# A change to a kernel

A Trainium2 kernel in raw Bass. Each change is traced through the code before it is run; then its result is given, and at the end why.

## The inputs

From the reference program:

~~~python
kernel_name = 'mk_recurrent_d1_jaxref_r8_4da4af'
~~~

The reference program's inputs, by name, type and shape:

~~~text
L0_attn_x: float32 [8, 512, 128]
L0_attn_Wkqv: float32 [4, 128, 384]
L0_attn_Wm1: float32 [4, 128, 256]
L0_attn_bm1: float32 [4, 256]
L0_attn_Wm2: float32 [4, 128, 128]
L0_attn_bm2: float32 [4, 128]
L0_attn_gn_g: float32 [4, 128]
L0_attn_gn_b: float32 [4, 128]
L0_attn_Wf1: float32 [4, 128, 256]
L0_attn_bf1: float32 [4, 256]
L0_attn_Wf2: float32 [4, 256, 128]
L0_attn_bf2: float32 [4, 128]
L0_attn_ln_g: float32 [4, 128]
L0_attn_ln_b: float32 [4, 128]
L0_ffn_gate_w: float32 [128, 8]
L0_ffn_w1: float32 [8, 128, 512]
L0_ffn_b1: float32 [8, 512]
L0_ffn_w2: float32 [8, 512, 128]
L0_ffn_b2: float32 [8, 128]
~~~

## The kernel

This version passes the check below. Parts that the changes do not touch are left out, as marked.

~~~python
import concourse.bass as bass
from concourse import mybir
from contextlib import ExitStack
def retention_moe_kernel(nc, x, Wkqv, Wm1, bm1, Wm2, bm2, gn_g, gn_b, Wf1, bf1, Wf2, bf2, ln_g, ln_b,
                         gate_w, w1, b1, w2, b2, row_floor, out):
    f32 = mybir.dt.float32
    f32r = mybir.dt.float32r
    i32 = mybir.dt.int32
    u32 = mybir.dt.uint32
    ALU = mybir.AluOpType
    ACT = mybir.ActivationFunctionType
    AX = mybir.AxisListType.X
    B, S, D = x.shape
    L = Wkqv.shape[0]
    E, FF = w1.shape[0], w1.shape[2]
    P = 128
    C = S // P
    KF = FF // P
    NT = B * C
# ... lines 20 to 31 stand in the diff
    with ctx:
        def sb(name, shape, dt=f32):
            return ctx.enter_context(nc.sbuf_tensor(name, shape, dt))
        def sem(name):
            return ctx.enter_context(nc.semaphore(name))
        pair = ctx.enter_context(nc.psum_tensor("pair", [P, 2, 512], f32))
        bank = {k: ctx.enter_context(nc.psum_tensor(f"bank{k}", [P, 512], f32)) for k in range(2, 8)}
        x_sb = sb("x_sb", [P, NT, D])
        xn = sb("xn", [P, NT, ROW])
        htok = sb("htok", [P, NT, H1])
        hT = sb("hT", [P, B, S])
        moe_w1 = sb("moe_w1", [P, E, FF + KF])
        moe_w2 = sb("moe_w2", [P, E, KF, D])
# ... lines 45 to 56 left out
        ident = sb("ident", [P, P])
        causal = sb("causal", [P, P])
        before = sb("before", [P, P])
# ... lines 60 to 76 left out
        zhat = sb("zhat", [P, 2, C, D])
# ... lines 78 to 107 left out
        wm1_sb = scratch[:, 3 * L * D:5 * L * D].rearrange("p (l f) -> p l f", l=L)
# ... lines 109 to 115 stand in the diff
        r_c = sb("r_c", [P, NT, E])
        r_oh = sb("r_oh", [P, NT, E])
        r_tot = sb("r_tot", [P, E, NT])
# ... lines 119 to 122 left out
        weight = sb("weight", [P, NT])
# ... lines 124 to 131 left out
        r_end = sb("r_end", [P, E])
        r_base = sb("r_base", [P, E])
        r_k = sb("r_k", [P, E, NT])
# ... lines 135 to 148 stand in the diff
        kqv_in, m1_in, rows_in, gate_in, floor_in = sem("kqv_in"), sem("m1_in"), sem("rows_in"), sem("gate_in"), sem("floor_in")
# ... lines 150 to 152 left out
        fill_made, filled_out = sem("fill_made"), sem("filled_out")
# ... lines 154 to 165 left out
        scattered = sem("scattered")
        pe_S, pe_q, pe_A, pe_u, pe_uT = sem("pe_S"), sem("pe_q"), sem("pe_A"), sem("pe_u"), sem("pe_uT")
        pe_g, pe_a, pe_w2, pe_gn, pe_f1 = sem("pe_g"), sem("pe_a"), sem("pe_w2"), sem("pe_gn"), sem("pe_f1")
        pe_z, pe_zT = sem("pe_z"), sem("pe_zT")
# ... lines 170 to 174 left out
        gn_done, y_done, G_done = sem("gn_done"), sem("y_done"), sem("G_done")
# ... lines 176 to 191 stand in the diff
            if not isinstance(v, int) or v > 0:
                eng.wait_ge(s, v)
# ... lines 194 to 199 left out
        def at(l, t, late, width, count):
# ... lines 201 to 204 left out
        LB = L * B
        LAG = 3
        PARTS = [("w", 0), ("f1", 0)] + [("w", l) for l in range(1, L)] + [("f1", l) for l in range(1, L)]
# ... lines 208 to 258 stand in the diff
                sp.dma_start(x_sb[:, b * C:(b + 1) * C, :],
# ... lines 260 to 262 left out
            sp.dma_start(wm1_sb, Wm1.rearrange("l p f -> p l f")).then_inc(m1_in, 16)
            for b in range(2, 6):
                load_x(b)
            sp.dma_start(gate_sb[:, :], gate_w).then_inc(gate_in, 16)
            load_x(6)
            load_x(7)
            for v, r in ((bm1.rearrange("l (k p) -> (l k) p", p=P), R_BM1), (bm2, R_BM2), (gn_g, R_GG),
                         (gn_b, R_GB), (bf1.rearrange("l (k p) -> (l k) p", p=P), R_BF1), (bf2, R_BF2),
                         (ln_g, R_LG), (ln_b, R_LB)):
                sp.dma_start(rows[r:r + v.shape[0], :], v).then_inc(rows_in, 16)
            sp.dma_start(all_f1[:, :, :], Wf1.rearrange("l p f -> p l f")).then_inc(f1_in, 16)
            sp.dma_start(floor_sb[:, :], row_floor).then_inc(floor_in, 16)
            sp.dma_start(b1_rows[:, :], b1.rearrange("e (k p) -> (e k) p", p=P)).then_inc(bias1_in, 16)
            sp.dma_start(all_w2[:, :, :], Wm2.rearrange("l p d -> p l d")).then_inc(w2_in, 16)
            sp.dma_start(all_f2[:, :, :, :].rearrange("p l k d -> p (l k) d"),
# ... lines 278 to 290 stand in the diff
            sp.wait_ge(filled_out, 32)
            sp.wait_ge(part_made, parts_made("w", L - 1))
            sp.dma_start(moe_w2[:, :, :, :].rearrange("p e k d -> p (e k) d"),
                         w2.rearrange("e (k p) d -> p (e k) d", p=P)).then_inc(experts_in, 16)
            sp.wait_ge(scattered, 16 * NT)
# ... lines 296 to 332 stand in the diff
            pool.memset(half_neg[:, :], -0.5).then_inc(const_made, 1)
            pool.memset(mean_of[:, :], 1.0 / D).then_inc(const_made, 1)
            pool.wait_ge(const_made, 1)
            pool.affine_select(out=ident[:, :], in_=ones[:, 0:P], compare_op=ALU.is_equal, fill=0.0, base=0,
                               pattern=[[-1, P]], channel_multiplier=1).then_inc(const_made, 1)
            pool.affine_select(out=causal[:, :], in_=ones[:, 0:P], compare_op=ALU.is_ge, fill=0.0, base=0,
                               pattern=[[1, P]], channel_multiplier=-1).then_inc(const_made, 1)
# ... lines 340 to 350 stand in the diff
            pool.iota(tile_at[:, :], pattern=[[1, TILES]], base=0, channel_multiplier=0,
                      allow_small_or_imprecise_dtypes=True).then_inc(ids_made, 1)
            pool.iota(filled[:, :], pattern=[[P, NT]], base=0, channel_multiplier=0,
# ... lines 354 to 381 left out
            def scatter(l, t, place):
                if not (l == 0 and t in SCATTERS):
                    return
                start = sum(sum(SCATTERS[k]) for k in SCATTERS if k < t) + sum(SCATTERS[t][:place])
# ... lines 386 to 411 stand in the diff
                    pool.wait_ge(hg_done, n + 1)
                    pool.tensor_tensor(htok[:, b * C:(b + 1) * C, 0:D], zhat[:, b % 2, :, :],
                                       all_lb[:, li, :].unsqueeze(1).broadcast_to([P, C, D]), ALU.add)\
# ... lines 415 to 417 left out
                if first and t == B - 1:
# ... lines 419 to 428 stand in the diff
                scatter(l, t, 1)
                if w := at(l, t, 2, B, LB):
                    ln_pow(w[0], w[1])
# ... lines 432 to 473 stand in the diff
            for t in range(LAG):
                step(L, t)
        @block.scalar
        def _(act):
            act.dma_start(wkqv_sb, Wkqv.rearrange("l p f -> p l f")).then_inc(kqv_in, 16)
            for b in range(B + 1):
                if b < B:
                    act.wait_ge(x_shift, b + 1)
                    for c in range(C - 1):
                        k = b * C + c
                        last = act.activation(xn[:, k, 0:D], x_sb[:, k, :], ACT.Identity, bias=x_nb[:, k:k + 1],
                                              scale=x_rs[:, k:k + 1])
# ... lines 486 to 489 left out
                if 1 <= b <= L:
                    act.wait_ge(pe_wT, b)
# ... lines 492 to 504 stand in the diff
                    n, b, li = w
# ... lines 506 to 508 left out
                    act.activation(th_sb[:, :], bank[3][:, :], ACT.Tanh, bias=all_par[:, li, GATE_B:GATE_B + 1],
                                   scale=0.5).then_inc(th_done, 1)
                    act.activation(gg_sb[:, :], bank[3][:, :], ACT.Identity, bias=all_par[:, li, GATE_B:GATE_B + 1],
                                   scale=0.5).then_inc(gg_done, 1)
            def layernorm(l, t):
                if w := at(l, t, 3, B, LB):
                    n, b, _ = w
                    act.wait_ge(z_half, n + 1)
                    for c in range(C // 2, C):
                        last = act.activation(zhat[:, b % 2, c, :], bank[7][:, c * D:(c + 1) * D], ACT.Identity,
# ... lines 519 to 534 stand in the diff
                    act.activation(q_sb[:, :], pair[:, 0, :], ACT.Copy).then_inc(q_done, 1)
            def step(l, t):
                first = l == 0
                ends = l == L
# ... lines 539 to 554 left out
                if w := at(l, t, 2, B, LB):
                    if w[0] == 0:
                        act.wait_ge(fb_done, 1)
                    for i, k in enumerate(halves(l, t)):
                        act.wait_ge(pe_f1, w[0] * 2 + i + 1)
# ... lines 560 to 577 stand in the diff
                    act.activation(uT_h[:, :], bank[2][:, :], ACT.Copy).then_inc(uT_done, 1)
                if first and 1 <= t < B - 1:
                    queries(l, t + 1)
                if w := at(l, t, 1, B, LB):
# ... lines 582 to 588 stand in the diff
        def _(dve):
            loaded = {}
# ... lines 591 to 602 left out
            def ln_shifts(k, b):
                dve.wait_ge(ln_rstd, k + 1)
                dve.scalar_tensor_tensor(ln_nb[:, b % 2, :], ln_mv[:, b % 2, :, 0], -1.0, ln_rs[:, b % 2, :],
                                         ALU.mult, ALU.mult).then_inc(ln_shift, 1)
# ... lines 607 to 654 left out
            def gelu_bias():
# ... lines 656 to 658 left out
                dve.tensor_copy(moe_w1[:, :, FF:FF + KF], bank[7][:, 2 * L:2 * L + E * KF]
                                .rearrange("p (e k) -> p e k", k=KF)).then_inc(fb_done, 1)
# ... lines 661 to 681 left out
            def expert_weight():
# ... lines 683 to 689 stand in the diff
                dve.wait_ge(pe_prefix, 1)
# ... lines 691 to 710 left out
            def find_experts():
# ... lines 712 to 714 left out
                dve.tensor_scalar(tile_e[:, :], tile_ef[:, :], float(E - 1), None, ALU.min).then_inc(route_done, 1)
            u_pair = pair[:, :, 0:2 * H1].rearrange("p k (c w) -> p k c w", c=2)
# ... lines 717 to 739 stand in the diff
                dve.tensor_tensor(y, y, over_c(all_lb), ALU.mult).then_inc(e_last, 1)
# ... lines 741 to 753 stand in the diff
                    dve.tensor_tensor(uT_l[:, :], bank[2][:, :], uT_h[:, :], ALU.subtract).then_inc(uT_split, 1)
            def gn_moments(l, t):
                if w := at(l, t, 1, B, LB):
# ... lines 757 to 760 left out
                    dve.scalar_tensor_tensor(gn_nv[:, :], gn_m[:, 0:1], gn_m[:, 0:1], gn_m[:, 1:2],
                                             ALU.mult, ALU.subtract).then_inc(gn_chain, 1)
                    dve.wait_ge(gn_chain, n * 4 + 2)
                    dve.tensor_scalar(gn_ve[:, :], gn_nv[:, :], -1.0, EPS, ALU.mult, ALU.add).then_inc(gn_var, 1)
            def step(l, t):
                first = l == 0
                ends = l == L
                if w := at(l, t, 0, B, LB):
                    n, b, _ = w
                    dve.wait_ge(pe_S, n + 1)
                    dve.tensor_copy(S_sb[:, 0, :], pair[:, 1, 0:H1]).then_inc(S_part, 1)
# ... lines 772 to 808 left out
                if w := at(l, t, 0, B, LB):
# ... lines 810 to 822 left out
                    dve.tensor_tensor(u_sb[:, :, :].rearrange("p (k c) d -> p k c d", k=2), u_pair[:, :, :, 0:D],
                                      rs3[:, :].rearrange("p (k c) -> p k c", k=2).unsqueeze(3)
                                      .broadcast_to([P, 2, C // 2, D]), ALU.mult).then_inc(u_done, 1)
# ... lines 826 to 844 left out
                if first and t == 2:
# ... lines 846 to 861 stand in the diff
                if w := at(l, t, 1, B, LB):
# ... lines 863 to 869 left out
                    dve.scalar_tensor_tensor(gn_bi[:, :], gn_d[:, :], gn_sc[:, :], all_par[:, li, GN_B:GN_B + 1],
# ... lines 871 to 885 stand in the diff
                    need(dve, htok_done, n - 1)
                    dve.wait_ge(ln_shift, n + 1)
                    for c in range(C // 2):
# ... lines 889 to 924 stand in the diff
        def _(pe):
            mm = nc.tensor.matmul
# ... lines 927 to 933 left out
            def products(l):
# ... lines 935 to 938 left out
                mm(dst[:, D:3 * D], src[:, 2 * D:3 * D], wm1_sb[:, l, :], start=True, stop=True).then_inc(pe_prod, 1)
# ... lines 940 to 950 left out
            for b in range(B):
# ... lines 952 to 971 left out
                if b == B - 1:
                    pe.wait_ge(rows_in, 16 * 8)
                    pe.transpose(bank[6][:, 0:NROWS], rows[:, :], ident[0:NROWS, 0:NROWS]).then_inc(pe_rows, 1)
            pe.wait_ge(col_made, 2)
            pe.wait_ge(prod_done, L)
# ... lines 977 to 1019 stand in the diff
                mm(dst[:, :], weights[:, 0, cols], low[:, :], start=False, stop=True).then_inc(done, 1)
            def gelu_first(l, t, i):
                if w := at(l, t, 2, B, LB):
# ... lines 1023 to 1029 stand in the diff
                        pe.wait_ge(y_done, n + 1)
                    need(pe, G_done, 2 * n)
# ... lines 1032 to 1039 stand in the diff
                    else:
# ... lines 1041 to 1047 stand in the diff
                        last = pe.transpose(bank[7][:, c * P:(c + 1) * P], zhat[:, b % 2, c, :], ident[:, :])
                    last.then_inc(pe_zT, 1)
            def u_by_feature(l, t):
                if w := at(l, t, 0, B, LB):
# ... lines 1052 to 1054 left out
                    for c in range(C):
                        last = pe.transpose(bank[2][:, c * P:(c + 1) * P], u_sb[:, c, :], ident[:, :])
                    last.then_inc(pe_uT, 1)
# ... lines 1058 to 1064 stand in the diff
                    pe.wait_ge(G_done, 2 * n + 2)
# ... lines 1066 to 1071 left out
            def means(l, t):
                if w := at(l, t, 1, B, LB):
# ... lines 1074 to 1077 left out
                    mm(bank[3][:, 0:2], mean_of[:, :], gs[:, :], start=True, stop=True).then_inc(pe_gn, 1)
            def step(l, t):
# ... lines 1080 to 1142 left out
                if w := at(l, t, 1, B, LB):
# ... lines 1144 to 1148 left out
                    mm(bank[6][:, :], all_w2[:, li, :], gg_sb[:, :], start=True, stop=True).then_inc(pe_w2, 1)
# ... lines 1150 to 1158 left out
                tile_back(l, t, LATE)
# ... lines 1160 to 1166 stand in the diff
                    pe.wait_ge(route_done, 1)
# ... lines 1168 to 1182 left out
    B, S, D = inputs['L0_attn_x'].shape
# ... lines 1184 to 1190 left out
~~~

## The check

Each version is built for the chip and then run in the instruction-level simulator with its race detector on. The run must end, and the outputs must be finite and agree with the reference within bounds. A version can fail by a data race, a semaphore race, a deadlock, NaN or inf, wrong values, a read of memory that it has not written, or a refusal by the build. The simulator fills memory that was never written with NaN and refuses most reads of bytes that still belong to an earlier tile. The race detector takes semaphore waits and drains, with what follows from them, as order. Queue order serves between TensorE's matmuls and transposes, except in the row-tile case below; on another engine it does not order a compute instruction's write after an earlier compute instruction's read, whatever the distance. It also counts as data races, when nothing orders them, two engines on one PSUM bank and 32-partition quadrant, reads included; two matmuls from different row tiles of one tiling mode into one bank and quadrant; and two Pool instructions in which different Q7 cores both read or both write the same 16 partitions, the cores being counted from each operand's start partition. A wait on an engine's compute instruction covers its earlier compute instructions. Most reads of SBUF or PSUM bytes last written under another tensor's name are refused, padding included.

## Change 1, to the kernel above

~~~diff
--- before.py
+++ after.py
@@ -20,12 +20,13 @@
     TOK = B * S
     SLOT_TILES = (TOK + E * (P - 1)) // P
     H1 = D + 1
-    ROW = D + 2
+    ROW = D + 3
     EPS = 1e-5
     TILE_LAG = 2
-    TURN_TILES = SLOT_TILES // (L - 1)
-    TILES = SLOT_TILES + TILE_LAG
-    assert D == P and SLOT_TILES % (L - 1) == 0 and KF == C and B == 2 * L and TURN_TILES == 13
+    TILES = SLOT_TILES
+    TURNS = TILES + TILE_LAG
+    RING = 5
+    assert D == P and KF == C and B == 2 * L and TILES == 39
     x_slots = nc.dram_tensor("x_slots", [TILES * P, ROW], f32, kind="Internal").ap()
     y_rows = nc.dram_tensor("y_rows", [TOK + TILES * P, D], f32, kind="Internal").ap()
     ctx = ExitStack()
@@ -109,7 +110,7 @@
         wT_sb = [scratch[:, (5 * L + 3 * i) * D:(5 * L + 3 * i + 3) * D] for i in range(2)]
         fill = scratch[:, (5 * L + 6) * D:(5 * L + 6) * D + H1]
         b1_rows = sb("b1_rows", [E * KF, P])
-        fill_id = sb("fill_id", [P, TILES], i32)
+        fill_info = sb("fill_info", [P, TILES, 2])
         TE = NT * E
         r_lg = sb("r_lg", [P, NT, E])
         r_a = sb("r_a", [P, NT, E])
@@ -135,14 +136,12 @@
         r_te = sb("r_te", [P, TILES, E])
         tile_ef = sb("tile_ef", [P, TILES])
         tile_e = sb("tile_e", [P, TILES], i32)
-        xt = [sb(f"xt{i}", [P, ROW]) for i in range(5)]
-        yt = [sb(f"yt{i}", [P, D]) for i in range(5)]
-        tile_ids = [sb(f"tile_ids{i}", [P, 1], i32) for i in range(5)]
-        slot_ids = sb("slot_ids", [P, TILES], i32)
+        xt = [sb(f"xt{i}", [P, D]) for i in range(RING)]
+        yt = [sb(f"yt{i}", [P, D]) for i in range(RING)]
+        slot_info = sb("slot_info", [P, TILES, 2])
         xtT = sb("xtT", [P, P])
-        w1_t = [sb(f"w1_t{i}", [P, FF + KF]) for i in range(5)]
+        w1_t = [sb(f"w1_t{i}", [P, FF + KF]) for i in range(RING)]
         h_T = sb("h_T", [P, FF])
-        half_w = sb("half_w", [P, NT])
         y_tok = moe_w1[:, :, :].rearrange("p e f -> p (e f)")[:, 0:B * S].rearrange("p (b s) -> p b s", b=B)
         th_y = xn
         x_in = [sem(f"x_in{b}") for b in range(B)]
@@ -176,16 +175,15 @@
         z_half, part_made = sem("z_half"), sem("part_made")
         uT_split, y_high, y_split = sem("uT_split"), sem("y_high"), sem("y_split")
         z_done, hg_done, htok_done, hT_done = sem("z_done"), sem("hg_done"), sem("htok_done"), sem("hT_done")
-        xt_in = [sem(f"xt_in{i}") for i in range(5)]
-        yt_out = [sem(f"yt_out{i}") for i in range(5)]
-        yt_zeroed = sem("yt_zeroed")
-        ids_in, ids_set = sem("ids_in"), sem("ids_set")
-        w1_in = [sem(f"w1_in{i}") for i in range(5)]
+        xt_in = [sem(f"xt_in{i}") for i in range(RING)]
+        yt_out = [sem(f"yt_out{i}") for i in range(RING)]
+        info_in, yt_weighed = sem("info_in"), sem("yt_weighed")
+        w1_in = [sem(f"w1_in{i}") for i in range(RING)]
         pe_xt, xtT_done, pe_h, h_done = sem("pe_xt"), sem("xtT_done"), sem("pe_h"), sem("h_done")
         pe_y, yt_done = sem("pe_y"), sem("yt_done")
         y_in = [sem(f"y_in{b}") for b in range(B)]
-        e_half, e_th, e_silu, e_weighed = sem("e_half"), sem("e_th"), sem("e_silu"), sem("e_weighed")
-        e_s, e_last, dve_out, pool_out = sem("e_s"), sem("e_last"), sem("dve_out"), sem("pool_out")
+        half_set, e_th, e_silu = sem("half_set"), sem("e_th"), sem("e_silu")
+        e_s, e_last, dve_out = sem("e_s"), sem("e_last"), sem("dve_out")
         out_done = sem("out_done")
         block = ctx.enter_context(nc.Block())
         def need(eng, s, v):
@@ -208,51 +206,31 @@
         def parts_made(what, l):
             return 2 * (PARTS.index((what, l)) + 1)
         EARLY, LATE = range(2)
-        FIRST_TURNS = [(B - 1, EARLY), (B - 1, LATE)]
-        TURNS = [[LATE] if t in (0, 3, 5) else [EARLY, LATE] for t in range(B)]
-        assert sum(map(len, TURNS)) == TURN_TILES and EARLY not in TURNS[0]
+        PLACES = [(s, place) for s in range(B - 1, LB) for place in (EARLY, LATE)
+                  if not (place == EARLY and s in (B, B + 7, B + 14))][:TURNS]
+        assert len(PLACES) == TURNS
         def turn(l, t, place):
-            if isinstance(l, int) and (l == 0 or l >= L):
-                if l == 0 and (t, place) in FIRST_TURNS:
-                    j = FIRST_TURNS.index((t, place))
-                    return j, TURN_TILES - TILE_LAG + j
-                return None
-            if place not in TURNS[t]:
-                return None
-            k = sum(map(len, TURNS[:t])) + TURNS[t].index(place)
-            return (l - 1) * TURN_TILES + TILE_LAG + k, k
+            at_ = (l * B + t, place)
+            return PLACES.index(at_) if at_ in PLACES else None
         def turns_before(l, t, place):
-            if l == 0:
-                return sum(at < (t, place) for at in FIRST_TURNS)
-            if isinstance(l, int) and l >= L:
-                return TILES
-            k = sum(map(len, TURNS[:t])) + sum(p < place for p in TURNS[t])
-            return (l - 1) * TURN_TILES + TILE_LAG + k
+            return sum(p < (l * B + t, place) for p in PLACES)
+        def turned(count):
+            return min(count, TILES)
         def parted(l, t):
-            return turn(l, t, EARLY) is not None and not (l == 0)
+            return turn(l, t, EARLY) is not None and l > 0
         def parted_steps(l, t):
-            early = [k for k in range(B) if EARLY in TURNS[k]]
-            return (l - 1) * len(early) + early.index(t) + 1
+            return sum(parted(k // B, k % B) for k in range(l * B + t + 1))
         def halves(l, t):
             return (0, 1) if parted(l, t) else (1, 0)
-        def first_turns(j):
-            return isinstance(j, int) and j < TILE_LAG
-        def buffer_of(k):
-            return k % 4 if k < 12 else 4
-        FIRST_BUFFERS = [buffer_of(TURN_TILES - TILE_LAG + j) for j in range(TILE_LAG)]
-        def used_before(l, k):
-            return (l - 1) * (3 if k < 12 else 1) + (k // 4 if k < 12 else 0)
-        def loaded_before(l, k):
-            if l == 0:
-                return 0
-            return used_before(l, k) + (1 if buffer_of(k) in FIRST_BUFFERS else 0)
+        def ring(i):
+            return i % RING
+        def rounds(i):
+            return i // RING
         LAST_B = B - 1
-        ORDER = [LAST_B] + list(range(B - 1))
-        DVE_OUT = [0, 1, LAST_B, 5, 6]
-        POOL_OUT = [2, 3, 4]
-        assert sorted(DVE_OUT + POOL_OUT) == list(range(B))
-        def nth(order, b):
-            return order.index(b) + 1
+        LAST_LAYER = LB - B
+        TANH_AT = {LB - 2: (0, 1, 2), LB - 1: (3, 4, 5), LB: (6, 7)}
+        SILU_AT = {LB - 2: (0, 1, 2), LB - 1: (3, 4, 5), LB: (6, 7)}
+        OUT_AT = {LB - 1: (0, 1, 2), LB: (3,), LB + 1: (4, 5), LB + 2: (6,)}
         @block.sync
         def _(sp):
             def load_x(b):
@@ -278,13 +256,12 @@
                          Wf2.rearrange("l (k p) d -> p (l k) d", p=P)).then_inc(f2_in, 16)
             sp.dma_start(all_lg[:, :, :], ln_g.partition_broadcast(P)).then_inc(ln_in, 16)
             sp.dma_start(all_lb[:, :, :], ln_b.partition_broadcast(P)).then_inc(ln_in, 16)
-            sp.wait_ge(fill_made, 2)
+            sp.wait_ge(fill_made, 3)
             slots = x_slots.rearrange("(t p) w -> p t w", p=P)
             sp.dma_start(slots[:, :, 0:H1],
                          fill.unsqueeze(1).broadcast_to([P, TILES, H1])).then_inc(filled_out, 16)
-            with nc.allow_non_contiguous_dma(reason="one word a slot"):
-                sp.dma_start(slots[:, :, H1:ROW].rearrange("p t w -> p (t w)"),
-                             fill_id[:, :].bitcast(f32)).then_inc(filled_out, 16)
+            with nc.allow_non_contiguous_dma(reason="two words a slot"):
+                sp.dma_start(slots[:, :, H1:ROW], fill_info[:, :, :]).then_inc(filled_out, 16)
             sp.dma_start(moe_w1[:, :, 0:FF], w1.rearrange("e p f -> p e f")).then_inc(experts_in, 16)
             sp.dma_start(moe_b2[:, :, :], b2.partition_broadcast(P)).then_inc(experts_in, 16)
             sp.wait_ge(prod_done, L)
@@ -296,37 +273,37 @@
             sp.wait_ge(experts_in, 48)
             sp.wait_ge(fb_done, 1)
             sp.wait_ge(route_done, 1)
-            def load_tile(j, k):
-                need(sp, pe_xt, j - TILE_LAG + 1 if j >= TILE_LAG else 0)
-                q = buffer_of(k)
-                sp.dma_start(xt[q][:, :], x_slots[bass.ds(j * P, P), :]).then_inc(xt_in[q], 16)
-                e = sp.value_load(tile_e[0:1, bass.ds(j, 1)], min_val=0, max_val=E - 1)
+            def load_tile(j):
+                need(sp, pe_xt, j - RING + 1)
+                need(sp, h_done, j - RING + 1)
+                q = ring(j)
+                sp.dma_start(xt[q][:, :], x_slots[j * P:(j + 1) * P, 0:D]).then_inc(xt_in[q], 16)
+                e = sp.value_load(tile_e[0:1, j:j + 1], min_val=0, max_val=E - 1)
                 sp.dma_start(w1_t[q][:, :], moe_w1[:, bass.ds(e, 1), :].rearrange("p a f -> p (a f)"))\
                     .then_inc(w1_in[q], 16)
-            for j in range(TILE_LAG):
-                load_tile(j, TURN_TILES - TILE_LAG + j)
-            with nc.allow_non_contiguous_dma(reason="one word a slot"):
-                sp.dma_start(slot_ids[:, :].bitcast(f32), slots[:, :, H1:ROW].rearrange("p t w -> p (t w)"))\
-                    .then_inc(ids_in, 16)
-            for l in range(1, L):
-                for k in range(TURN_TILES):
-                    load_tile((l - 1) * TURN_TILES + TILE_LAG + k, k)
-            for q in range(5):
-                sp.wait_ge(yt_out[q], 16 * (1 + used_before(L, q if q < 4 else 12)))
-            for q in range(5):
-                k = q + 8 if q < 4 else 12
-                sp.wait_ge(w1_in[q], 16 * (loaded_before(L - 1, k) + 1))
-            for b in ORDER:
+            for j in range(3):
+                load_tile(j)
+            with nc.allow_non_contiguous_dma(reason="two words a slot"):
+                sp.dma_start(slot_info[:, :, :], slots[:, :, H1:ROW]).then_inc(info_in, 16)
+            for j in range(3, TILES):
+                load_tile(j)
+            for q in range(RING):
+                last = max(i for i in range(TILES) if ring(i) == q)
+                sp.wait_ge(yt_out[q], 16 * (rounds(last) + 1))
+                sp.wait_ge(w1_in[q], 16 * (rounds(last) + 1))
+            for b in range(B):
                 sp.dma_start(y_tok[:, b, :].rearrange("p (c d) -> p c d", c=C),
                              y_rows[b * S:(b + 1) * S, :].rearrange("(c p) d -> p c d", p=P)).then_inc(y_in[b], 16)
-            for b in (0, 1, LAST_B, 2, 3, 5, 4, 6):
-                if b in DVE_OUT:
-                    sp.wait_ge(dve_out, nth(DVE_OUT, b))
-                else:
-                    sp.wait_ge(pool_out, nth(POOL_OUT, b))
+            for b in range(B - 1):
+                sp.wait_ge(dve_out, b + 1)
                 sp.dma_start(out[b].rearrange("(c p) d -> p c d", p=P),
                              y_tok[:, b, :].rearrange("p (c d) -> p c d", c=C)).then_inc(out_done, 16)
-            sp.wait_ge(out_done, 16 * B)
+            for i in range(2):
+                sp.wait_ge(dve_out, B + i)
+                half = slice(i * S // 2, (i + 1) * S // 2)
+                sp.dma_start(out[LAST_B, half].rearrange("(c p) d -> p c d", p=P),
+                             y_tok[:, LAST_B, half].rearrange("p (c d) -> p c d", c=C // 2)).then_inc(out_done, 16)
+            sp.wait_ge(out_done, 16 * (B + 1))
         @block.gpsimd
         def _(pool):
             pool.memset(ones[:, :], 1.0).then_inc(const_made, 1)
@@ -340,11 +317,12 @@
             pool.affine_select(out=before[:, :], in_=ones[:, 0:P], compare_op=ALU.is_gt, fill=0.0, base=0,
                                pattern=[[1, P]], channel_multiplier=-1).then_inc(const_made, 1)
             pool.memset(fill, 0.0).then_inc(fill_made, 1)
-            pool.iota(fill_id[:, :], pattern=[[P, TILES]], base=TOK, channel_multiplier=1)\
+            pool.memset(fill_info[:, :, 1], 0.0).then_inc(fill_made, 1)
+            pool.iota(fill_info[:, :, 0].bitcast(i32), pattern=[[P, TILES]], base=TOK, channel_multiplier=1)\
                 .then_inc(fill_made, 1)
             pool.memset(xn[:, :, D:H1], 1.0).then_inc(col_made, 1)
             pool.memset(htok[:, :, D:H1], 1.0).then_inc(col_made, 1)
-            pool.iota(xn[:, :, H1:ROW].rearrange("p t w -> p (t w)").bitcast(i32), pattern=[[P, NT]],
+            pool.iota(xn[:, :, H1].bitcast(i32), pattern=[[P, NT]],
                       base=0, channel_multiplier=1).then_inc(ids_made, 1)
             pool.iota(iota_e[:, :], pattern=[[1, E]], base=-E, channel_multiplier=0,
                       allow_small_or_imprecise_dtypes=True).then_inc(ids_made, 1)
@@ -386,26 +364,19 @@
                 if start == 0 and SCATTERS[t][place]:
                     pool.wait_ge(slots_found, 1)
                     pool.wait_ge(filled_out, 32)
+                    pool.wait_ge(half_set, 1)
                 for k in range(start, start + SCATTERS[t][place]):
                     pool.indirect_dma_start(x_slots[:, :], bass.IndirectOffsetOnAxis(ap=pos[:, k:k + 1], axis=0),
                                             xn[:, k, :], None).then_inc(scattered, 16)
-            def weigh(b):
-                pool.wait_ge(e_silu, nth(ORDER, b))
-                y = y_tok[:, b, :].rearrange("p (c d) -> p c d", c=C)
-                pool.tensor_tensor(y, y, half_w[:, b * C:(b + 1) * C].unsqueeze(2).broadcast_to([P, C, D]),
-                                   ALU.mult).then_inc(e_weighed, 1)
-            def add_x(b):
-                pool.wait_ge(e_s, b + 1)
-                pool.tensor_tensor(y_tok[:, b, :], y_tok[:, b, :],
-                                   x_sb[:, b * C:(b + 1) * C, :].rearrange("p c d -> p (c d)"), ALU.add)\
-                    .then_inc(pool_out, 1)
             def step(l, t):
                 first = l == 0
-                ends = l == L
                 w = at(l, t, 3, B, LB)
                 if w and w[0] != LB - 1:
                     n, b, li = w
-                    pool.wait_ge(pe_zT, n + 1)
+                    if n < LAST_LAYER:
+                        pool.wait_ge(pe_zT, n + 1)
+                    else:
+                        pool.wait_ge(z_done, n + 1)
                     pool.tensor_tensor(zhat[:, b % 2, :, :], zhat[:, b % 2, :, :],
                                        all_lg[:, li, :].unsqueeze(1).broadcast_to([P, C, D]), ALU.mult)\
                         .then_inc(hg_done, 1)
@@ -419,10 +390,6 @@
                     for k in range(1, L - 1):
                         split_f1(k)
                 tile_rows(l, t, LATE)
-                if ends and t == 1:
-                    weigh(2)
-                if first and t == 1:
-                    first_rows()
                 if w := at(l, t, 1, B, LB):
                     pool.wait_ge(gn_var, w[0] + 1)
                     pool.tensor_tensor(gn_rs[:, :], gn_ve[:, :], half_neg[:, 0:1], ALU.pow).then_inc(gn_rstd, 1)
@@ -432,42 +399,26 @@
                 if first and t == B - 1:
                     split_f1(L - 1)
                 scatter(l, t, 2)
-                if ends and t == 0:
-                    for b in (LAST_B, 0, 1):
-                        weigh(b)
-                if ends and t == 1:
-                    for b in (3, 4, 5, 6):
-                        weigh(b)
-                if ends and t == 2:
-                    for b in POOL_OUT:
-                        add_x(b)
             def tile_rows(l, t, place):
-                w = turn(l, t, place)
-                if w is None or first_turns(w[0]):
+                j = turn(l, t, place)
+                if j is None or j < TILE_LAG:
                     return
-                j, k = w
-                q = buffer_of(k)
-                pool.wait_ge(yt_out[q], 16 * (1 + used_before(l, k)))
-                pool.tensor_copy(tile_ids[q][:, :], slot_ids[:, bass.ds(j - TILE_LAG, 1)]).then_inc(ids_set, 1)
-                pool.wait_ge(ids_set, j - TILE_LAG + 1)
-                pool.wait_ge(yt_done, j - TILE_LAG + 1)
-                pool.indirect_dma_start(y_rows[:, :], bass.IndirectOffsetOnAxis(ap=tile_ids[q][:, :], axis=0),
-                                        yt[q][:, :], None).then_inc(yt_out[q], 16)
-            def first_rows():
-                for q in range(5):
-                    pool.memset(yt[q][:, :], 0.0).then_inc(yt_zeroed, 1)
-                    pool.tensor_copy(tile_ids[q][:, :], fill_id[:, q:q + 1]).then_inc(yt_zeroed, 1)
-                pool.wait_ge(yt_zeroed, 10)
-                for q in range(5):
-                    pool.indirect_dma_start(y_rows[:, :], bass.IndirectOffsetOnAxis(ap=tile_ids[q][:, :], axis=0),
-                                            yt[q][:, :], None).then_inc(yt_out[q], 16)
+                i = j - TILE_LAG
+                if i == 0:
+                    pool.wait_ge(info_in, 16)
+                pool.wait_ge(yt_done, i + 1)
+                pool.tensor_scalar(yt[ring(i)][:, :], yt[ring(i)][:, :], slot_info[:, i, 1:2], None, ALU.mult)\
+                    .then_inc(yt_weighed, 1)
+                pool.wait_ge(yt_weighed, i + 1)
+                pool.indirect_dma_start(y_rows[:, :],
+                                        bass.IndirectOffsetOnAxis(ap=slot_info[:, i, 0:1].bitcast(i32), axis=0),
+                                        yt[ring(i)][:, :], None).then_inc(yt_out[ring(i)], 16)
             for t in range(B):
                 step(0, t)
                 if t == 0:
                     split_f1(0)
                     for l in range(1, L):
                         split_w(l)
-            pool.wait_ge(ids_in, 16)
             for l in range(1, L):
                 for t in range(B):
                     step(l, t)
@@ -492,13 +443,14 @@
                     need(act, pe_prod, b - 2)
                     act.activation(wT_sb[(b - 1) % 2], bank[2 + (b - 1) % 2][:, 0:3 * D], ACT.Copy)\
                         .then_inc(wT_done, 1)
-            def tile_gelu(w):
-                if w is not None and not (isinstance(w[0], int) and w[0] < 1):
-                    j, k = w
-                    act.wait_ge(pe_h, j)
-                    for i in range(KF):
-                        last = act.activation(h_T[:, i * P:(i + 1) * P], bank[5][:, i * P:(i + 1) * P], ACT.Gelu,
-                                              bias=w1_t[buffer_of((k - 1) % TURN_TILES)][:, FF + i:FF + i + 1])
+            def tile_gelu(j):
+                if j is not None and 1 <= j <= TILES:
+                    i = j - 1
+                    act.wait_ge(pe_h, i + 1)
+                    need(act, pe_y, i)
+                    for k in range(KF):
+                        last = act.activation(h_T[:, k * P:(k + 1) * P], bank[5][:, k * P:(k + 1) * P], ACT.Gelu,
+                                              bias=w1_t[ring(i)][:, FF + k:FF + k + 1])
                     last.then_inc(h_done, 1)
             def gate(l, t):
                 if w := at(l, t, 1, B, LB):
@@ -519,16 +471,13 @@
                                               bias=ln_nb[:, b % 2, c:c + 1], scale=ln_rs[:, b % 2, c:c + 1])
                     last.then_inc(z_done, 1)
             def late_turn_before(l, t):
-                if EARLY in TURNS[t] or l == 0 or l >= L:
+                if turn(l, t, EARLY) is not None or l * B + t == 0:
                     return None
-                return turn(l, t - 1, LATE) if t else ((l - 1) * TURN_TILES + TILE_LAG - 1, TURN_TILES - 1)
+                return turn(l, t - 1, LATE) if t else turn(l - 1, B - 1, LATE)
             def tanh_y(b):
                 act.wait_ge(y_in[b], 16)
-                for c in range(C):
-                    k = b * C + c
-                    last = act.activation(th_y[:, k, 0:D], y_tok[:, b, c * D:(c + 1) * D], ACT.Tanh,
-                                          scale=half_w[:, k:k + 1])
-                last.then_inc(e_th, 1)
+                act.activation(th_y[:, b * C:(b + 1) * C, 0:D], y_tok[:, b, :].rearrange("p (c d) -> p c d", c=C),
+                               ACT.Tanh).then_inc(e_th, 1)
             def queries(l, t):
                 if w := at(l, t, 0, B, LB):
                     act.wait_ge(pe_q, w[0] + 1)
@@ -560,18 +509,15 @@
                         act.activation(G_sb[:, k, :], bank[3 + k][:, :], ACT.Gelu,
                                        bias=all_par[:, w[2], F_B + k:F_B + k + 1]).then_inc(G_done, 1)
                 w = at(l, t, 3, B, LB)
-                if w and w[0] != LB - 1:
+                if w and w[0] < LAST_LAYER:
                     n, b, li = w
                     act.wait_ge(pe_zT, n + 1)
                     act.activation(hT[:, b, :], bank[7][:, :], ACT.Identity, bias=all_par[:, li, LN_B:LN_B + 1],
                                    scale=all_par[:, li, LN_G:LN_G + 1]).then_inc(hT_done, 1)
-                if ends and t == 0:
-                    act.wait_ge(e_half, 1)
-                    act.wait_ge(scattered, 16 * NT)
-                    for b in ORDER[:3]:
-                        tanh_y(b)
-                if ends and t == 1:
-                    for b in ORDER[3:]:
+                if l * B + t in TANH_AT:
+                    if l * B + t == LB - 2:
+                        act.wait_ge(scattered, 16 * NT)
+                    for b in TANH_AT[l * B + t]:
                         tanh_y(b)
                 if w := at(l, t, 0, B, LB):
                     act.wait_ge(pe_uT, w[0] + 1)
@@ -582,7 +528,7 @@
                     act.wait_ge(gn_affine, w[0] + 1)
                     act.activation(y_sb[:, :], bank[6][:, :], ACT.Identity, bias=gn_bi[:, :],
                                    scale=gn_sc[:, :]).then_inc(gn_done, 1)
-                if EARLY in TURNS[(t + 1) % B]:
+                if turn(l + (t + 1) // B, (t + 1) % B, EARLY) is not None:
                     tile_gelu(turn(l, t, LATE))
             steps(act, step, L, B, LAG)
         @block.vector
@@ -683,7 +629,7 @@
                 dve.wait_ge(r_exp, 1)
                 chain(dve.tensor_reduce(r_sum[:, :], r_a[:, :, :], AX, ALU.add))
                 chain(dve.reciprocal(weight[:, :], r_sum[:, :]))
-                dve.tensor_scalar(half_w[:, :], weight[:, :], 0.5, None, ALU.mult).then_inc(e_half, 1)
+                dve.tensor_scalar(xn[:, :, H1 + 1], weight[:, :], 0.5, None, ALU.mult).then_inc(half_set, 1)
             prefix = bank[5][:, 0:TE].rearrange("p (t e) -> p t e", e=E)
             total = bank[5][:, TE:2 * TE].rearrange("p (t e) -> p t e", e=E)
             def count_tokens():
@@ -717,23 +663,23 @@
             def tokens(v, b):
                 return v[:, b * C:(b + 1) * C, 0:D]
             def silu_y(b):
-                dve.wait_ge(e_th, nth(ORDER, b))
+                dve.wait_ge(e_th, b + 1)
                 y = y_tok[:, b, :].rearrange("p (c d) -> p c d", c=C)
                 dve.scalar_tensor_tensor(y, tokens(th_y, b), 1.0, y, ALU.add, ALU.mult).then_inc(e_silu, 1)
-            def times_s(b):
-                dve.wait_ge(e_weighed, nth(ORDER, b))
-                if b > 4:
+            def outputs(bs):
+                for b in bs:
+                    dve.wait_ge(e_silu, b + 1)
                     dve.wait_ge(htok_done, LB - B + b + 1)
-                y = y_tok[:, b, :].rearrange("p (c d) -> p c d", c=C)
-                dve.tensor_tensor(y, y, tokens(htok, b), ALU.mult).then_inc(e_s, 1)
-            def add_x(b):
-                dve.wait_ge(e_s, b + 1)
-                y = y_tok[:, b, :].rearrange("p (c d) -> p c d", c=C)
-                dve.tensor_tensor(y, y, tokens(x_sb, b), ALU.add).then_inc(dve_out, 1)
+                    y = y_tok[:, b, :].rearrange("p (c d) -> p c d", c=C)
+                    dve.tensor_tensor(y, y, tokens(htok, b), ALU.mult).then_inc(e_s, 1)
+                for b in bs:
+                    dve.wait_ge(e_s, b + 1)
+                    y = y_tok[:, b, :].rearrange("p (c d) -> p c d", c=C)
+                    dve.tensor_tensor(y, y, tokens(x_sb, b), ALU.add).then_inc(dve_out, 1)
             def prepare_last():
                 y = y_tok[:, LAST_B, :].rearrange("p (c d) -> p c d", c=C)
                 over_c = lambda v: v[:, L - 1, :].unsqueeze(1).broadcast_to([P, C, D])
-                dve.wait_ge(e_weighed, 1)
+                dve.wait_ge(e_silu, B)
                 dve.wait_ge(ln_in, 32)
                 dve.tensor_tensor(tokens(th_y, LAST_B), y, over_c(all_lg), ALU.mult).then_inc(e_last, 1)
                 dve.wait_ge(e_last, 1)
@@ -741,13 +687,15 @@
                 dve.wait_ge(e_last, 2)
                 dve.tensor_tensor(y, y, tokens(x_sb, LAST_B), ALU.add).then_inc(e_last, 1)
             def finish_last():
-                y = y_tok[:, LAST_B, :].rearrange("p (c d) -> p c d", c=C)
-                g = tokens(th_y, LAST_B)
-                dve.wait_ge(z_done, LB)
-                dve.wait_ge(e_last, 3)
-                dve.tensor_tensor(g, zhat[:, LAST_B % 2, :, :], g, ALU.mult).then_inc(e_last, 1)
-                dve.wait_ge(e_last, 4)
-                dve.tensor_tensor(y, y, g, ALU.add).then_inc(dve_out, 1)
+                for i in range(2):
+                    half = slice(i * C // 2, (i + 1) * C // 2)
+                    y = y_tok[:, LAST_B, :].rearrange("p (c d) -> p c d", c=C)[:, half, :]
+                    g = tokens(th_y, LAST_B)[:, half, :]
+                    dve.wait_ge((z_half, z_done)[i], LB)
+                    dve.wait_ge(e_last, 3 + i)
+                    dve.tensor_tensor(g, zhat[:, LAST_B % 2, half, :], g, ALU.mult).then_inc(e_last, 1)
+                    dve.wait_ge(e_last, 4 + i)
+                    dve.tensor_tensor(y, y, g, ALU.add).then_inc(dve_out, 1)
             def split_u(l, t):
                 if w := at(l, t, 0, B, LB):
                     dve.wait_ge(uT_done, w[0] + 1)
@@ -846,16 +794,13 @@
                     find_slots()
                 if first and t == 3:
                     find_experts()
-                if ends and t == 1:
-                    prepare_last()
-                    for b in (0, 1):
-                        times_s(b)
-                        add_x(b)
-                    for b in (2, 3):
-                        silu_y(b)
                 tile_out(l, t, LATE)
                 for stage in (gn_moments, split_u) if first and 2 <= t < B - 1 else (split_u, gn_moments):
                     stage(l, t)
+                if l * B + t in (LB - 1, LB + 1):
+                    outputs(OUT_AT[l * B + t])
+                if l * B + t == LB + 1:
+                    prepare_last()
                 if w := at(l, t, 2, B, LB):
                     dve.wait_ge(pe_z, w[0] + 1)
                     ln_stats(w[0], w[1])
@@ -871,15 +816,12 @@
                                              ALU.mult, ALU.add).then_inc(gn_affine, 1)
                 if w := at(l, t, 2, B, LB):
                     ln_moments(w[0], w[1])
-                if ends and t == 1:
-                    silu_y(4)
                 tile_in(l, t, LATE)
                 if w := at(l, t, 1, B, LB):
                     n, b, _ = w
                     dve.wait_ge(gn_done, n + 1)
                     dve.tensor_tensor(y_sb[:, :], y_sb[:, :], hT[:, b, :], ALU.add).then_inc(y_done, 1)
-                if t + 1 < B:
-                    tile_expert(l, t + 1, EARLY)
+                tile_expert(l + (t + 1) // B, (t + 1) % B, EARLY)
                 if w := at(l, t, 2, B, LB):
                     n, b, _ = w
                     ln_shifts(n, b)
@@ -889,36 +831,33 @@
                         last = dve.tensor_scalar(zhat[:, b % 2, c, :], bank[7][:, c * D:(c + 1) * D],
                                                  ln_rs[:, b % 2, c:c + 1], ln_nb[:, b % 2, c:c + 1], ALU.mult, ALU.add)
                     last.then_inc(z_half, 1)
-                if ends and t == 0:
-                    for b in ORDER[:3]:
-                        silu_y(b)
-                if ends and t == 1:
-                    for b in (5, 6):
-                        silu_y(b)
+                for b in SILU_AT.get(l * B + t, ()):
+                    silu_y(b)
+                if l * B + t == LB:
+                    outputs(OUT_AT[LB])
+                if l * B + t == LB + 1:
                     finish_last()
-                if ends and t == 2:
-                    for b in (2, 3, 4):
-                        times_s(b)
-                    for b in (5, 6):
-                        times_s(b)
-                        add_x(b)
+                if l * B + t == LB + 2:
+                    outputs(OUT_AT[LB + 2])
             def tile_out(l, t, place_):
-                w = turn(l, t, place_)
-                if w is None or first_turns(w[0]):
+                j = turn(l, t, place_)
+                if j is None or j < TILE_LAG:
                     return
-                j, k = w
-                q = buffer_of(k)
+                i = j - TILE_LAG
                 bias = moe_b2[:, bass.ds(loaded[place_], 1), :].rearrange("p a f -> p (a f)")
-                dve.wait_ge(yt_out[q], 16 * (1 + used_before(l, k)))
-                dve.wait_ge(pe_y, j - TILE_LAG + 1)
-                dve.tensor_tensor(yt[q][:, :], bank[5][:, 0:D], bias, ALU.add).then_inc(yt_done, 1)
+                need(dve, yt_out[ring(i)], 16 * rounds(i))
+                dve.wait_ge(pe_y, i + 1)
+                dve.tensor_tensor(yt[ring(i)][:, :], bank[5][:, 0:D], bias, ALU.add).then_inc(yt_done, 1)
             def tile_expert(l, t, place_):
-                w = turn(l, t, place_)
-                if w is not None and not first_turns(w[0]):
-                    loaded[place_] = dve.value_load(tile_e[0:1, bass.ds(w[0] - TILE_LAG, 1)], min_val=0, max_val=E - 1)
+                j = turn(l, t, place_)
+                if j is not None and j >= TILE_LAG:
+                    i = j - TILE_LAG
+                    loaded[place_] = dve.value_load(tile_e[0:1, i:i + 1], min_val=0, max_val=E - 1)
             def tile_in(l, t, place_):
-                if w := turn(l, t, place_):
-                    dve.wait_ge(pe_xt, w[0] + 1)
+                j = turn(l, t, place_)
+                if j is not None and j < TILES:
+                    dve.wait_ge(pe_xt, j + 1)
+                    need(dve, pe_h, j)
                     dve.tensor_copy(xtT[:, :], bank[4][:, 0:P]).then_inc(xtT_done, 1)
             steps(dve, step, L, B, LAG)
         @block.tensor
@@ -977,43 +916,40 @@
             pe.wait_ge(xT_done, B)
             loaded = {}
             def tile_expert(l, t, place):
-                w = turn(l, t, place)
-                if w is not None and not first_turns(w[0]):
-                    loaded[place] = pe.value_load(tile_e[0:1, bass.ds(w[0] - TILE_LAG, 1)], min_val=0, max_val=E - 1)
+                j = turn(l, t, place)
+                if j is not None and j >= TILE_LAG:
+                    i = j - TILE_LAG
+                    loaded[place] = pe.value_load(tile_e[0:1, i:i + 1], min_val=0, max_val=E - 1)
             def tile_back(l, t, place):
-                w = turn(l, t, place)
-                if w is None or first_turns(w[0]):
+                j = turn(l, t, place)
+                if j is None or j < TILE_LAG:
                     return
-                j, k = w
+                i = j - TILE_LAG
                 e = loaded[place]
-                pe.wait_ge(h_done, j - 1)
-                for i in range(KF):
-                    last = mm(bank[5][:, 0:D], h_T[:, i * P:(i + 1) * P],
-                              moe_w2[:, bass.ds(e, 1), i, :].rearrange("p a d -> p (a d)"),
-                              start=i == 0, stop=i == KF - 1)
+                pe.wait_ge(h_done, i + 1)
+                for k in range(KF):
+                    last = mm(bank[5][:, 0:D], h_T[:, k * P:(k + 1) * P],
+                              moe_w2[:, bass.ds(e, 1), k, :].rearrange("p a d -> p (a d)"),
+                              start=k == 0, stop=k == KF - 1)
                 last.then_inc(pe_y, 1)
             def tile_front(l, t, place, gelu_read):
-                w = turn(l, t, place)
-                if w is None:
+                j = turn(l, t, place)
+                if j is None:
                     return
-                j, k = w
-                if not (isinstance(j, int) and j < 1):
-                    if k:
-                        q, count = buffer_of(k - 1), loaded_before(l, k - 1) + 1
-                    else:
-                        q, count = buffer_of(TURN_TILES - 1), loaded_before(l - 1, TURN_TILES - 1) + 1
-                    pe.wait_ge(w1_in[q], 16 * count)
-                    pe.wait_ge(xtT_done, j)
-                    need(pe, yt_done, j - 1)
-                    for i in range(KF):
-                        last = mm(bank[5][:, i * P:(i + 1) * P], w1_t[q][:, i * P:(i + 1) * P], xtT[:, :],
+                if 1 <= j <= TILES:
+                    i = j - 1
+                    pe.wait_ge(w1_in[ring(i)], 16 * (rounds(i) + 1))
+                    pe.wait_ge(xtT_done, i + 1)
+                    need(pe, yt_done, i)
+                    for k in range(KF):
+                        last = mm(bank[5][:, k * P:(k + 1) * P], w1_t[ring(i)][:, k * P:(k + 1) * P], xtT[:, :],
                                   start=True, stop=True)
                     last.then_inc(pe_h, 1)
-                q = buffer_of(k)
-                pe.wait_ge(xt_in[q], 16 * (loaded_before(l, k) + 1))
-                need(pe, xtT_done, j)
-                pe.wait_ge(G_done, gelu_read)
-                pe.transpose(bank[4][:, 0:P], xt[q][:, 0:D], ident[:, :]).then_inc(pe_xt, 1)
+                if j < TILES:
+                    pe.wait_ge(xt_in[ring(j)], 16 * (rounds(j) + 1))
+                    need(pe, xtT_done, j)
+                    pe.wait_ge(G_done, gelu_read)
+                    pe.transpose(bank[4][:, 0:P], xt[ring(j)][:, :], ident[:, :]).then_inc(pe_xt, 1)
             def parts_product(dst, weights, cols, high, low, done):
                 mm(dst[:, :], weights[:, 0, cols], high[:, :], start=True, stop=False)
                 mm(dst[:, :], weights[:, 1, cols], high[:, :], start=False, stop=False)
@@ -1023,7 +959,7 @@
                     n, b, li = w
                     k = halves(l, t)[i]
                     if parted(l, t):
-                        if t in (1, 2):
+                        if b in (0, 7):
                             pe.wait_ge(part_made, parts_made("f1", li))
                         pe.wait_ge(y_split, parted_steps(l, t))
                     else:
@@ -1032,8 +968,8 @@
                     if k == 0:
                         need(pe, gg_done, n + 2 if not (isinstance(n, int) and n + 2 > LB) else LB)
                     else:
-                        if not (l == 0):
-                            need(pe, xtT_done, turns_before(l, t, LATE))
+                        if l:
+                            need(pe, xtT_done, turned(turns_before(l, t, LATE)))
                     cols = slice(k * D, (k + 1) * D)
                     if parted(l, t):
                         parts_product(bank[3 + k], f1_parts[:, li], cols, y_h, y_l, pe_f1)
@@ -1041,7 +977,7 @@
                         mm(bank[3 + k][:, :], all_f1[:, li, cols], y_sb[:, :], start=True, stop=True).then_inc(pe_f1, 1)
             def zhat_by_feature(l, t):
                 w = at(l, t, 3, B, LB)
-                if w and w[0] != LB - 1:
+                if w and w[0] < LAST_LAYER:
                     n, b, _ = w
                     pe.wait_ge(z_done, n + 1)
                     for c in range(C):
@@ -1058,7 +994,9 @@
             def gelu_second(l, t):
                 if w := at(l, t, 2, B, LB):
                     n, b, li = w
-                    need(pe, hT_done, n)
+                    need(pe, hT_done, min(n, LAST_LAYER))
+                    if n > LAST_LAYER:
+                        pe.wait_ge(z_done, n)
                     if n == 0:
                         pe.wait_ge(fb_done, 1)
                         pe.wait_ge(f2_in, 16)
@@ -1160,7 +1098,7 @@
                 if first:
                     tile_front(l, t, EARLY, n2 * 2 + 2)
                 for stage in ((gelu_second, means, u_by_feature) if first and 2 <= t < B - 1 else
-                              (u_by_feature, gelu_second, means)):
+                              (means, gelu_second) if l == L else (u_by_feature, gelu_second, means)):
                     stage(l, t)
                 tile_front(l, t, LATE, n2 * 2 + 2)
                 if l == 0 and t == B - 2:
~~~

### Trace

1. The hunks in order:
- Sizes: `ROW = D + 3`, `TILES = SLOT_TILES` (39), `TURNS` 41, `RING = 5`; resizes `x_slots`, `y_rows`.
- Buffers: `fill_id` becomes `fill_info`, `slot_ids` becomes `slot_info`; `xt` narrows to D; `tile_ids` and `half_w` go.
- Semaphores: `info_in`, `yt_weighed`, `half_set` come; `ids_in`, `ids_set`, `yt_zeroed`, `e_half`, `e_weighed`, `pool_out` go.
- Schedule: `PLACES`, `turn`, `ring`, `rounds`, `TANH_AT`, `SILU_AT`, `OUT_AT`.
- SP: fill, tile loads, `y_in` loads, output stores on `dve_out` alone.
- Pool: fill columns, scatter wait, weighing in `tile_rows`; `weigh`, `add_x`, `first_rows` removed.
- ACT: `tile_gelu`, tanh in one instruction, `hT` only for n < 24.
- DVE: half weight into `xn`, `outputs`, `finish_last` by halves, new placement, `tile_*`.
- PE: `tile_*`, bank 4 and bank 7 waits, stage order for `l == L`.

2. Constants. `B == 2 * L`, `KF == C`, 39 tiles, and the output views indicate B=8, L=4, LB=32, C=4 and E=8 (5112 // 128 = 39). `PLACES` starts at step 7: turns 0, 1 at s=7, turn 2 at s=8 (LATE only), 3 and 4 at s=9, 15 at s=15 LATE, 28 at s=22 LATE, 39 and 40 at s=28. That is 41 turns, so `assert len(PLACES) == TURNS` holds.

3. Slot contents. Are all columns of `x_slots` written before reading? `slots[:, :, 0:H1]` gets zeros, and `slots[:, :, H1:ROW]` gets `fill_info`, whose column 0 is the iota and column 1 the memset; `sp.wait_ge(fill_made, 3)` covers the three Pool writes. Scatters wait `filled_out` 32 and `half_set` 1, then write whole rows of 131. SP waits `scattered` before loading. Filler ids end below TOK + 39*128, inside `y_rows`. Closed.

4. Weights. Old: tanh(half_w·y), (1+th)·y, times half_w. New: yt is multiplied by half the weight from `slot_info[:, i, 1:2]` first, then tanh(y) and (1+th)·y. Same value. The operand is an fp32 [P,1] in SBUF, legal for Pool, and `pool.wait_ge(info_in, 16)` at i=0 orders it.

5. The yt ring. i=0..4 need no free wait; i=5 waits `yt_out[0]` at 16; i=38 uses buffer 3, round 7, waiting 112. Pool waits `yt_done` i+1, multiplies in place, waits `yt_weighed` i+1, then issues the DMA. DVE's overwrite waits for that DMA. SP's final waits, 16*(rounds+1), give 128 for buffers 0..3 and 112 for buffer 4, matching 8, 8, 8, 8, 7 uses. Closed.

6. Loads and front. `load_tile(5)` waits `pe_xt` 1 and `h_done` 1: tile 0 has been transposed and its gelu, the last reader of `w1_t[0]`, is done. Turn 1 raises `pe_h`; its gelu runs in step 8 through `late_turn_before`, before turn 2's `tile_back` waits `h_done` 1. Turn 39 handles tile 38's h with `xtT_done` 39, and DVE's `tile_in` makes exactly 39. Turn 40 has no h and no transpose. `turned` caps the bank 4 wait at 39. No cycle appears. PE's calls to `tile_expert` lie in left-out lines.

7. Last layer, bank 7. `hT_done` stops at 24. `gelu_second` for n=25 waits `z_done` 25; ACT raised it after `z_half`, so both readers of the previous z are finished. For n=24, `hT_done` 24 suffices. Pool for n ≥ 24 waits `z_done` n+1 before multiplying zhat, and DVE's next write to that half waits `need(dve, htok_done, n - 1)`. Closed.

8. Stage order at `l == L`. `means` writes `bank[3][:, 0:2]` now ahead of `gelu_second`, whose `pe.wait_ge(G_done, 2 * n + 2)` used to cover ACT's gelu read of bank 3. Whether `means` has its own wait is in left-out lines, so this stays undecided.

9. The tail for progress. ACT tanh at s=30, 31, 32 covers b=0..2, 3..5, 6..7, each followed by `silu_y` in DVE's same step. `finish_last` at s=33 waits `z_done` 32, which ACT raises at s=34 after `z_half` 32, already raised by DVE earlier in s=33. ACT needs nothing of DVE beyond that. No deadlock.

10. Does the order of `dve_out` increments match SP's counts? `OUT_AT = {LB - 1: (0, 1, 2), LB: (3,), LB + 1: (4, 5), LB + 2: (6,)}`. DVE steps:
- s=31: b=0, 1, 2 raise it to 3.
- s=32: b=3 gives 4.
- s=33: `outputs` of 4, 5 gives 6; later in the same step `finish_last()` runs, and each half ends in `.then_inc(dve_out, 1)`, giving 7 and 8.
- s=34: `outputs(OUT_AT[LB + 2])` handles b=6 and gives 9.

SP runs `for b in range(B - 1): sp.wait_ge(dve_out, b + 1)`, so the store of b=6 waits for 7. Value 7 is the first half of batch 7, not batch 6. The halves then wait for 8 and 9, one increment later than theirs.

11. Could another wait still order the b=6 store? The other waits on SP before it include `pe_xt`, `h_done`, `yt_out`, `w1_in` and lower `dve_out` values. None follows from DVE's s=34 work. The store reads `y_tok[:, 6, :]`, while DVE's `tensor_tensor(y, y, tokens(htok, b), ALU.mult)` and the add of `x_sb` into the same bytes come after the increment to 7, and also after DVE's wait for `z_done` 32. Nothing makes either side wait for the other. `silu_y(6)` at s=32 did write the bytes, so the read is of written memory, but of an unfinished value. The Trainium skill's DMA page says DMA engines do not wait on semaphores themselves; the issuing sequencer's wait is the only guard, and here it names the wrong event.

12. Class. All `dve_out` increments come from DVE in its own order, so the count is not ambiguous and this is not a semaphore race. It is an unordered DMA read against DVE writes in SBUF, on every schedule. Wrong values for batch 6 would follow, but the race detector reports the access pair. The bank 3 question in step 8, if real, is of the same class. Forecast: a data race on `y_tok[:, 6, :]`.

Verdict before the run: it fails with a data race (chance of passing: 4 in 100).

### Result

The version failed with a data race.

~~~text
RaceCondition: Single-core race (core 0)
WRITE(moe_w1) without proper synchronization with prior op READ(moe_w1) that updates out_done to 112, but this WRITE only waited on out_done >= 0. The prior op is SDMA packets on HWDGE queue of SP (qSPDynamicHW) engines 0,1,2,3,4,5,6,7,8,9,10,11,12,13,14,15 (#123 on engine 0).
Prior Instruction I-853 :  SP DMACopy wait:S[dve_out]>=7 out=[dt.float32@out_set+393216:[[128, 128], [16384, 4], [1, 128]]] in=[dt.float32@moe_w1_set+3072:[[4128, 128], [128, 4], [1, 128]]] queue=qSPDynamicHW mode=Copy oob_is_err=True cce_op=AluOpType.bypass single_packet=False ant_dge_precooked=True  update:S[out_done]+=16
Current Instruction I-5568 : DVE TensorTensor wait:S[htok_done]>=31 out=[dt.float32@moe_w1_set+3072:[[4128, 128], [1, 512]]] in=[dt.float32@moe_w1_set+3072:[[4128, 128], [1, 512]], dt.float32@htok_set+3096:[[4128, 128], [129, 4], [1, 128]]] op=AluOpType.mult  update:S[e_s]++1
~~~

## Trying a fix

Steps 10 and 11 found this fault. I-853 is SP's store of batch 6 behind `dve_out` at 7; it raises `out_done` to 112. I-5568 is DVE's `htok` product in `outputs`, on the same bytes at `moe_w1_set+3072`. SP's store order must match DVE's increments.

~~~diff
--- before.py
+++ after.py
@@ -295,13 +295,16 @@
                 sp.dma_start(y_tok[:, b, :].rearrange("p (c d) -> p c d", c=C),
                              y_rows[b * S:(b + 1) * S, :].rearrange("(c p) d -> p c d", p=P)).then_inc(y_in[b], 16)
-            for b in range(B - 1):
+            for b in range(B - 2):
                 sp.wait_ge(dve_out, b + 1)
                 sp.dma_start(out[b].rearrange("(c p) d -> p c d", p=P),
                              y_tok[:, b, :].rearrange("p (c d) -> p c d", c=C)).then_inc(out_done, 16)
             for i in range(2):
-                sp.wait_ge(dve_out, B + i)
+                sp.wait_ge(dve_out, B - 1 + i)
                 half = slice(i * S // 2, (i + 1) * S // 2)
                 sp.dma_start(out[LAST_B, half].rearrange("(c p) d -> p c d", p=P),
                              y_tok[:, LAST_B, half].rearrange("p (c d) -> p c d", c=C // 2)).then_inc(out_done, 16)
+            sp.wait_ge(dve_out, B + 1)
+            sp.dma_start(out[B - 2].rearrange("(c p) d -> p c d", p=P),
+                         y_tok[:, B - 2, :].rearrange("p (c d) -> p c d", c=C)).then_inc(out_done, 16)
             sp.wait_ge(out_done, 16 * (B + 1))
         @block.gpsimd
~~~

SP now stores batches 0 to 5 at `dve_out` 1 to 6, the halves of batch 7 at 7 and 8, and batch 6 at 9, as DVE raises them. Nine stores still give 144 on `out_done`. DVE waits for none of them, so no cycle arises. The bank 3 question of step 8 concerns accesses before I-5568 and was not reported, so it is likely closed; a hidden numerical fault remains the main risk. Chance of passing: 90 in 100.

The patched version passed the check.

The run confirms that batch 6's store, issued once `dve_out` reaches 9, is ordered after its add, and that nine stores still fit the final wait of 144; the patched version was not run on a chip. The patch cures the fault and keeps the change whole, giving up only batch 6's store ahead of the two halves. The try's sentence that SP's store order must match DVE's increments is too strict: SP could have kept its order with batch 6's store waiting for 9 and the halves for 7 and 8. Moving batch 6's multiply and add, with its increment, ahead of `finish_last()` on DVE was another place to mend. The forecast's "likely closed" for bank 3 rests on left-out lines.

## Why change 1 failed

Where one engine's compute instructions raise a counting semaphore for several items, a wait for less than the total names an item only through that engine's issue order. Before the change SP took its value from explicit lists: `nth(DVE_OUT, b)` on `dve_out` and `nth(POOL_OUT, b)` on `pool_out`. With `b + 1` on one count, batch b has to be among the first `b + 1` increments that DVE makes; batch 6 was the ninth. A chip could return wrong values for batch 6: the code lets the store read it before its multiply and add (not run).

The trace in hindsight. The forecast of a data race on batch 6 was right. Steps 10 and 11 decided it and hold. The other recounts agree: 41 turns, 39 tiles, final `yt_out` waits of 128 and 112.

Step 2 inferred the shapes; the message's offsets bear out 512 elements in each of 128 partitions per batch. Step 8 left `means` on bank 3 open because its waits are in left-out lines; the patched version keeps that stage order and the check found no race there, though no chip has run it.

To carry over. Where one counting semaphore, raised by one engine's compute instructions, stands for several items, list the producer's increments in issue order, across steps, and see that each consumer's wait value is at or past the increment of the item it uses.
